# A change to a kernel

A Trainium2 kernel in raw Bass. Each change is traced through the code before it is run; then its result is given, and at the end why.

## The inputs

From the reference program:

~~~python
kernel_name = 'mk_conv_attn_hybrid_d2_conv_nchw256_r2_608108'
~~~

The reference program's inputs, by name, type and shape:

~~~text
x: float32 [8, 128, 32, 32]
L0_conv_wq: float32 [16, 128]
L0_conv_bq: float32 [16]
L0_conv_wk: float32 [16, 128]
L0_conv_bk: float32 [16]
L0_conv_wv: float32 [128, 128]
L0_conv_bv: float32 [128]
L1_attn_g_in_w: float32 [384, 128]
L1_attn_g_in_b: float32 [384]
L1_attn_g_out_w: float32 [128, 128]
L1_attn_g_out_b: float32 [128]
L1_attn_t_in_w: float32 [384, 128]
L1_attn_t_in_b: float32 [384]
L1_attn_t_out_w: float32 [128, 128]
L1_attn_t_out_b: float32 [128]
L1_attn_fus_w1: float32 [256, 256]
L1_attn_fus_b1: float32 [256]
L1_attn_fus_w2: float32 [128, 256]
L1_attn_fus_b2: float32 [128]
L1_attn_ffn_w1: float32 [256, 128]
L1_attn_ffn_b1: float32 [256]
L1_attn_ffn_w2: float32 [128, 256]
L1_attn_ffn_b2: float32 [128]
L1_attn_gn_g: float32 [128]
L1_attn_gn_b: float32 [128]
L1_attn_fn_g: float32 [128]
L1_attn_fn_b: float32 [128]
L1_ffn_gate_w: float32 [128, 8]
L1_ffn_gate_b: float32 [8]
L1_ffn_w1: float32 [8, 128, 512]
L1_ffn_b1: float32 [8, 512]
L1_ffn_w2: float32 [8, 512, 128]
L1_ffn_b2: float32 [8, 128]
~~~

## The kernel

This version passes the check below. Parts that the changes do not touch are left out, as marked.

~~~python
from contextlib import ExitStack
import numpy as np
import concourse.bass as bass
from concourse import mybir
F32 = mybir.dt.float32
BF16 = mybir.dt.bfloat16
U32 = mybir.dt.uint32
ALU = mybir.AluOpType
ACT = mybir.ActivationFunctionType
AX = mybir.AxisListType
P = 128
B = 8
N = 1024
C = 128
NT = N // P
HT = NT // 2
HN = N // 2
D = 16
HEADS = C // D
QH = 4
# ... lines 21 to 32 left out
KROWS = TERMS * D
KM = KROWS + 3
GROUPS = 2 * NT
TILES = GROUPS * QH
E = 8
CAP = (5 * B * N) // (4 * E)
# ... lines 39 to 48 left out
NORM_STEPS = 5
SCRATCH_LOADS = 2 * B + E * CT // NT
XT_CHUNKS = [(0, 512), (512, 512), (1024, 256)]
MASKED = -1.0e30
FIRST_CONV = ([("conv_exp", 0, j) for j in range(NT)]
              + [u for i in range(HT) for u in (("conv_exp", 1, 2 * i), ("conv_exp", 1, 2 * i + 1), ("conv_pv", i))]
# ... lines 55 to 61 stand in the diff
    + [u for h in range(2) for u in [("fuse1", 0, h), ("fuse1", 1, h), ("fuse2", h)]]
    + [u for h in range(2) for u in [("x1_channels", h), ("ffn1", 0, h), ("ffn1", 1, h), ("ffn2", h)]]
    + [("n2_channels", h) for h in range(2)] + [("logits",), ("ranks",)]
)
TAIL_TURN = {u: n for n, u in enumerate(TAIL_USES)}
TAIL_COUNT = (B - 1) * (len(TAIL_USES) + 2) + 2
END_USES = [("o_tokens", 0), ("o_channels", 1), ("o_tokens", 1), ("o_channels", 0), ("fuse1", 0), ("fuse1", 1),
            ("fuse2",), ("x1_channels",), ("ffn1", 0), ("ffn1", 1), ("ffn2",), ("n2_channels",), ("logits",),
# ... lines 70 to 76 stand in the diff
    "pv_group": [("pe", 1.0, 0.25)],
    "weights": [("sp", 3.0, 15.0), ("pe", 8.0, 0.2), ("dve", 8.0, 0.2), ("act", 0.1, 0.2)],
    "o_copy": [("act", 0.55, 0.2)],
    "max_tile": [("pe", 0.22, 0.22), ("dve", 0.6, 0.1)],
    "guard": [("dve", 1.3, 0.1), ("pe", 0.11, 0.3)],
    "guard_rows": [("dve", 0.2, 0.2), ("sp", 1.9, 3.5)],
# ... lines 83 to 102 left out
    "o_channels": [("pe", 0.45, 0.3), ("act", 0.54, 0.1)],
# ... lines 104 to 108 left out
    "local_out": [("dve", 2.3, 0.2)],
# ... lines 110 to 125 left out
    "logits": [("pe", 1.75, 0.3), ("dve", 1.75, 0.2)],
    "ranks": [("pe", 0.4, 0.3), ("act", 0.3, 0.2), ("dve", 4.2, 0.2)],
# ... lines 128 to 148 left out
EARLIER = {"head": 0.0, "maxima": 5.0, "scores": 0.0, "tail": 0.0, "local": 1.0}
# ... lines 150 to 156 left out
class Steps:
# ... lines 158 to 163 left out
    def add(self, chain, ahead, step, *before, banks=None, at=0.0):
        n = len(self.steps)
        deps = [(self.found[x], None) for x in before if x in self.found]
        held = None
        if banks:
            name, count = banks
            uses = self.uses.setdefault(name, [])
            if len(uses) >= count:
                held = uses[-count]
            uses.append(n)
        self.steps.append((chain, ahead, step, deps, held, at))
        self.found[ahead, step] = n
    def turns(self, banks):
        return {(self.steps[n][1], self.steps[n][2]): k for k, n in enumerate(self.uses[banks])}
    def plan(self):
        parts, before = [], []
        part_of, last_in, early, ready = {}, {}, [], []
        for n, (chain, ahead, step, deps, held, from_) in enumerate(self.steps):
            for k, (engine, time, arrives) in enumerate(PARTS[step[0]]):
# ... lines 183 to 198 left out
                before.append(b)
        way = [0.0] * len(parts)
        for k in reversed(range(len(parts))):
            way[k] += parts[k][1] + parts[k][2]
            for b in before[k]:
                way[b] = max(way[b], way[k])
        done, free, orders = {}, {}, {}
        opens, left = [[] for _ in parts], [len(b) for b in before]
        for k, b in enumerate(before):
# ... lines 208 to 210 left out
        while todo:
            at = {}
            for k in todo:
                at[k] = max([free.get(parts[k][0], 0.0), ready[k]] + [done[b] for b in before[k]])
# ... lines 215 to 223 left out
            orders.setdefault(engine, []).append(step)
            todo.remove(k)
            for x in opens[k]:
                left[x] -= 1
                if not left[x]:
# ... lines 229 to 235 stand in the diff
def head_a(s, a, ps=HEAD_PS):
    for h in range(2):
        s.add("head", a, ("conv_qk", h), (a, ("load_x",)), (a - 1, ("keep",)), banks=ps)
    split_of(s, a, 0, ("split_low0",), ("conv_qk", 1))
    s.add("split", a, ("conv_stacks",), (a, ("split_low0",)), (a - 1, ("conv_exp", 1, NT - 1)))
# ... lines 241 to 253 left out
def conv_exp(s, a, h, j, ps, *before):
    s.add("head", a, ("conv_exp", h, j), (a, ("conv_guard",)), (a, ("weights",)), (a - 1, ("split_low", 1)),
          *before, banks=ps)
# ... lines 257 to 261 left out
def conv_half(s, a, h, ps=HEAD_PS):
# ... lines 263 to 275 left out
def head_b(s, a, ps=HEAD_PS):
# ... lines 277 to 284 left out
    if a == B - 1:
        local_rows(s, a, ps)
def maxima(s, a, quad):
    for t in range(TILES):
        s.add("maxima", a, ("max_tile", quad, t), (a, ("key_stacks", quad)),
              (a, ("query_stacks", quad, t // (TILES // 2))), banks=MAX_PS)
    s.add("maxima", a, ("guard", quad), (a, ("max_tile", quad, TILES - 1)), banks=MAX_PS)
    s.add("maxima", a, ("guard_rows", quad), (a, ("guard", quad)),
          (a, ("guard_rows", 0)) if quad else (a - 1, ("guard_rows", 1)))
def scores(s, a, quad):
# ... lines 295 to 301 left out
    for n in range(TILES):
        s.add("scores", a, ("score_tile", quad, n), (a, ("guard_rows", quad)), (a, ("pv_group", quad, n // QH - 2)),
              banks=SCORE_PS)
# ... lines 305 to 307 left out
def local_attention(s, a):
    for g in range(NT // 2):
        s.add("local", a, ("local_dot", g), (a, ("local_out", g - 1)) if g else (a - 1, ("local_out", NT // 2 - 1)),
# ... lines 311 to 313 left out
        s.add("local", a, ("local_out", g), (a, ("local_sum", g)), (a - 1, ("o_channels", 1, 1)))
def tail_a(s, a):
    for q in range(QUADS):
        for h in range(2):
            s.add("tail", a, ("o_tokens", q, h), (a, ("o_copy", q, h)), banks=TAIL_PS)
    s.add("tail", a, ("recall",), (a, ("keep",)), (a - 1, ("store_t2",)))
    for w in range(2):
        for h in range(2):
            s.add("tail", a, ("o_channels", w, h), (a, ("o_tokens", 1, 1)),
                  *([(a, ("local_out", NT // 2 - 1))] if w else []), banks=TAIL_PS)
    s.add("tail", a, ("bias",), (a, ("recall",)))
def tail_b(s, a):
    def hidden(name, h, *before):
        for m in range(2):
            s.add("tail", a, (name, m, h), *before, (a, (name, 0, h) if m else (name, 1, h - 1)), banks=TAIL_PS)
    def normed(name, after):
        for h in range(2):
            s.add("tail", a, ("stats_" + name, h), (a, (after, h)))
        for h in range(2):
            s.add("tail", a, ("norm_" + name, h), (a, ("stats_" + name, h)),
                  *([(a - 1, ("route",))] if name == "t2" else []))
            if name == "u":
                s.add("tail", a, ("affine_u", h), (a, ("norm_u", h)))
    for h in range(2):
        hidden("fuse1", h, (a, ("o_channels", 1, 1)))
        s.add("tail", a, ("fuse2", h), (a, ("fuse1", 1, h)), (a, ("bias",)), (a - 1, ("store_t2",)), banks=TAIL_PS)
    normed("u", "fuse2")
    for h in range(2):
        s.add("tail", a, ("x1_channels", h), (a, ("norm_u", h)), banks=TAIL_PS)
        hidden("ffn1", h, (a, ("x1_channels", h)))
        s.add("tail", a, ("ffn2", h), (a, ("ffn1", 1, h)), (a, ("affine_u", h)), banks=TAIL_PS)
    normed("v", "ffn2")
    normed("t2", "norm_v")
    s.add("tail", a, ("store_t2",), (a, ("norm_v", 1)))
    for h in range(2):
        s.add("tail", a, ("n2_channels", h), (a, ("norm_t2", h)), banks=TAIL_PS)
    s.add("tail", a, ("logits",), (a, ("n2_channels", 1)), banks=TAIL_PS)
    s.add("tail", a, ("ranks",), (a, ("logits",)), banks=TAIL_PS)
    s.add("tail", a, ("route",), (a, ("ranks",)))
def stacks(s, a, quad):
    for h in range(2):
        s.add("queries", a, ("query_stacks", quad, h), (a, ("split_low", 1)),
              (a - 1, ("score_tile", quad, TILES // 2 * (h + 1) - 1)))
        if h == 0:
            n = 2 * a + quad - KEY_SLOTS
            s.add("keys", a, ("key_stacks", quad), (a, ("split_low", 2)), (n // 2, ("score_tile", n % 2, TILES - 1)))
def values(s, a):
    for h in range(2):
        s.add("tail", a, ("global_v", h), (a, ("a_channels", 1)), (a - 1, ("pv_group", 1, GROUPS - 1)), banks=TAIL_PS)
def end_of_half(s, a, h):
    chain, ps = f"end{h}", (f"end{h}", 2)
    def add(name, *args, ps=None, before=()):
        s.add(chain, a, ("end_" + name, h, *args), *before, banks=ps)
    def done(name, *args):
        return (a, ("end_" + name, h, *args))
    add("o_tokens", 0, ps=ps, before=[(a, ("o_copy", 0, h)), (a, ("guard_rows", 1)), (a, ("local_qkv", NT - 1))])
    add("o_channels", 1, ps=ps, before=[(a, ("local_out", NT // 2 - 1)), (a - 1, ("logits",))])
    add("o_tokens", 1, ps=ps, before=[(a, ("o_copy", 1, h))])
    add("o_channels", 0, ps=ps, before=[done("o_tokens", 0), done("o_tokens", 1), (a - 1, ("ffn1", 1, 1))])
    for m in range(2):
        add("fuse1", m, ps=ps, before=[done("o_channels", 0), done("o_channels", 1), (a - 1, ("ffn2", 1))])
    add("fuse2", ps=ps, before=[done("fuse1", 1), (a, ("bias",)), (a - 1, ("store_t2",)), (a - 1, ("norm_t2", 1))])
    add("stats", 0, before=[done("fuse2")])
    add("norm_u", before=[done("stats", 0)])
    add("affine_u", before=[done("norm_u")])
    add("x1_channels", ps=ps, before=[done("norm_u")])
    for m in range(2):
        add("ffn1", m, ps=ps, before=[done("x1_channels")])
    add("ffn2", ps=ps, before=[done("ffn1", 1), done("affine_u")])
    add("stats", 1, before=[done("ffn2")])
    add("centre", before=[done("ffn2")])
    add("norm_v", before=[done("stats", 1), done("centre"), (a, ("bias",))])
    add("store", before=[done("norm_v")])
    add("stats", 2, before=[done("norm_v")])
    add("norm_t2", before=[done("stats", 2), (a - 1, ("route",))])
    add("n2_channels", ps=ps, before=[done("norm_t2")])
    add("logits", ps=ps, before=[done("n2_channels")])
    add("ranks", ps=ps, before=[done("logits")] + ([(a, ("end_ranks", 0))] if h else []))
    for i in range(HT):
        add("route", i, before=[done("ranks")])
def all_steps():
# ... lines 395 to 407 left out
    for a in range(B):
        if a + 2 < B:
# ... lines 410 to 415 left out
        if a + 1 < B:
# ... lines 417 to 420 left out
        if a + 1 < B:
# ... lines 422 to 425 left out
        if a + 2 < B:
            head_a(s, a + 2)
            conv_half(s, a + 2, 0)
    s.add("tail", B - 1, ("recall",), (B - 1, ("keep",)), (B - 2, ("store_t2",)))
    s.add("tail", B - 1, ("bias",), (B - 1, ("recall",)))
    for h in range(2):
        end_of_half(s, B - 1, h)
    s.keep_from = (B - 1, ("pv_group", 1, GROUPS - 1))
    return s.plan(), s.turns("head")
def hybrid_kernel(nc, x, wq, bq, wk, bk, wv, bv, g_in_w, g_in_b, g_out_w, g_out_b, t_in_w, t_in_b, t_out_w,
# ... lines 436 to 439 left out
    parts_d = nc.dram_tensor("parts_d", [B, 3, 2 * D, N], BF16).ap()
    gparts_d = nc.dram_tensor("gparts_d", [B, 2, HEADS, 3, D, N], BF16).ap()
    kv_d = nc.dram_tensor("kv_d", [B, N + 2 * PAD, 2 * C], F32)
    kv_a = kv_d.ap()
    ql_d = nc.dram_tensor("ql_d", [B, N, C], F32).ap()
    kept_d = nc.dram_tensor("kept_d", [B, 2, P, NT, C], F32).ap()
    t2_d = nc.dram_tensor("t2_d", [B * N, C], F32).ap()
    rows_d = nc.dram_tensor("rows_d", [E * CAP, ROW], F32).ap()
    ctx = ExitStack()
    with ctx:
        def sb(name, shape, dt=F32):
            return ctx.enter_context(nc.sbuf_tensor(name, shape, dt))
        def sem(name):
            return ctx.enter_context(nc.semaphore(name))
# ... lines 454 to 460 stand in the diff
        identb = sb("identb", [P, P], BF16)
        ones = sb("ones", [P, P])
        tri = sb("tri", [P, P])
        lmask = sb("lmask", [P, NT, WIN, LH])
        experts = sb("experts", [P, E])
        warm = sb("warm", [P, 1])
# ... lines 467 to 511 left out
        prob = sb("prob", [P, 2, QH, HN])
# ... lines 513 to 554 left out
        x_e = prob[:, :, :, :].rearrange("p a b c -> p (a b c)")[:, 0:CAP]
# ... lines 556 to 565 left out
        end_ps = [[bank[k] for k in END_BANKS[h]] for h in range(2)]
# ... lines 567 to 586 left out
        head_free = [sem(f"head_free{k}") for k in range(len(EARLY_BANKS))]
# ... lines 588 to 607 left out
        exp_made = sem("exp_made")
# ... lines 609 to 618 left out
        tail_free = sem("tail_free")
# ... lines 620 to 673 left out
        def after(eng, s, count):
            if not isinstance(count, int) or count > 0:
                eng.wait_ge(s, count)
        def head_turn(b, use):
            return head_turns[b, use]
        def head_seat(b, use):
# ... lines 680 to 682 left out
            return 0, n - sum(EARLY_ON[1:])
        def head_fill(pe, b, use):
            k, n = head_seat(b, use)
            after(pe, head_free[k], n)
# ... lines 687 to 689 left out
        def head_read(eng, b, use):
            head_filled(eng, b, use)
            k, _ = head_seat(b, use)
            return early_ps[k], head_free[k]
        def head_done(eng, b, use):
            k, n = head_seat(b, use)
            after(eng, head_free[k], n + 1)
        def key_slot(b, quad):
            return k_stack[(QUADS * b + quad) % KEY_SLOTS]
        def max_at(n):
            half, m = n // (TILES // 2), n % (TILES // 2)
# ... lines 701 to 711 left out
        def conv_prob(b, h):
            if isinstance(b, int) and b == 0 and h == 1:
                return prob[:, :, :, :].rearrange("p a b c -> p (a b) c")
            return cprob[:, :, :]
        def tail_done(eng, b, use):
            after(eng, tail_free, tail_count(b, use) + 1)
        def tail_count(b, use):
            if use[0] == "global_v":
                return (0 if isinstance(b, int) and b == 0 else (b - 1) * (TAIL_TURNS + 2) + 2) + use[1]
# ... lines 721 to 734 left out
        EARLY_USES = head_turns[1, ("conv_pv", HT - 1)] + 1
        EARLY_ON = [len(range(k, EARLY_USES, len(EARLY_BANKS))) for k in range(len(EARLY_BANKS))]
# ... lines 737 to 768 left out
        def _(sp):
# ... lines 770 to 915 left out
            sp.wait_ge(rows_out, B * NT * 16)
# ... lines 917 to 929 left out
        def _(pool):
# ... lines 931 to 939 left out
            for m in (ident, identb):
# ... lines 941 to 946 left out
            made_here(pool.memset(ck_stack[KROWS:KM, :], 1.0))
# ... lines 948 to 952 left out
            for s in k_stack:
                made_here(pool.memset(s[KROWS:KM, :, :], 1.0))
# ... lines 955 to 973 left out
            def wide(i, n=HT):
                return (bc[:, i, :] if isinstance(i, int) else i)[:, None, :].to_broadcast([P, n, C])
# ... lines 976 to 1008 left out
            def local_dot(b, g):
                after(pool, kv_in, b * 128 + 32 * (g + 1))
                if not (isinstance(b, int) and b == 0 and g == 0):
                    after(pool, ol_made, b * 4 + g)
                for i in range(2):
                    m = pool.tensor_tensor(lprod[:, i, :, :], ql_tok[:, i, None, :].to_broadcast([P, WIN, C]),
                                           kv_win[:, i, :, 0:C], ALU.mult)
                m.then_inc(lprod_made, 1)
            def local_sum(b, g):
                after(pool, local_step, b * 28 + 7 * g + 7)
                for i in range(2):
                    m = pool.tensor_tensor(
                        lprod[:, i, :, :].rearrange("p w (h d) -> p w h d", d=LD),
                        ls[:, i, :, :, None].to_broadcast([P, WIN, LH, LD]),
# ... lines 1023 to 1074 left out
            pool.wait_ge(t2_out, (B - 1) * 16)
# ... lines 1076 to 1084 left out
        def _(pe):
            mm = nc.tensor.matmul
            def turn(dst, src, n=P, identity=None):
                return nc.tensor.transpose(dst, src, ident[0:n, 0:n] if identity is None else identity)
            def transpose_weight(i):
                if i >= MAX_BANKS:
                    pe.wait_ge(weights_used, i - MAX_BANKS + 1)
                _, _, r = NAT[i]
                turn(max_ps[i % MAX_BANKS][:, 0:r], nat[0:r, i * C:(i + 1) * C], r).then_inc(weights_filled, 1)
# ... lines 1094 to 1098 left out
            def weights(b):
# ... lines 1100 to 1104 left out
                for k, w in enumerate("gt"):
                    mm(bank[6 + k][:, 0:2 * C], nat[:, WO[w] * C:(WO[w] + 1) * C], f1T[k], start=True, stop=True)\
                        .then_inc(weights_filled, 1)
                for m in range(2):
                    for k, name in enumerate(("go", "to")):
                        last = mm(bank[2][:, m:m + 1], f1T[k][:, m * C:(m + 1) * C],
# ... lines 1111 to 1119 left out
            def conv_qk(b, h):
                ps, full = head_fill(pe, b, ("conv_qk", h))
                after(pe, x_in, (b + 1) * 16)
                mm(ps[0:2 * D, :], cqkT[:, :], x_cm[:, h * HN:(h + 1) * HN], start=True, stop=True).then_inc(full, 1)
            def conv_v(b, h):
                ps, full = head_fill(pe, b, ("conv_v", h))
                for i in range(HT):
                    last = mm(ps[:, i * C:(i + 1) * C], x_cm[:, (HT * h + i) * P:(HT * h + i + 1) * P], cvw[:, :],
                              start=True, stop=True)
                last.then_inc(full, 1)
            def conv_max(b, t):
# ... lines 1131 to 1134 left out
                mm(ps[:, :], cq_stack[0:KROWS, i * P:(i + 1) * P], ck_stack[0:KROWS, j * HN:(j + 1) * HN],
                   start=True, stop=True).then_inc(full, 1)
            def conv_guard(b):
                ps, full = head_fill(pe, b, ("conv_guard",))
                if isinstance(b, int) and b == 0:
                    pe.wait_ge(consts_made, 2)
                after(pe, cguard_step, b * 6 + 6)
                turn(ps[:, :].bitcast(BF16)[0:3 * NT, 0:P], cneg_parts[:, :, :].rearrange("p s t -> p (s t)"),
                     identity=identb[:, :]).then_inc(full, 1)
            def conv_exp(b, h, j):
# ... lines 1145 to 1147 left out
                mm(ps[:, :], ck_stack[0:KM, j * P:(j + 1) * P], cq_stack[0:KM, h * HN:(h + 1) * HN],
                   start=True, stop=True).then_inc(full, 1)
            def conv_pv(b, i):
# ... lines 1151 to 1153 left out
                for j in range(NT):
                    last = mm(ps[:, 0:C + 1], conv_prob(b, i // HT)[:, j, (i % HT) * P:(i % HT + 1) * P], cv_tok[:, j, :],
# ... lines 1156 to 1163 left out
            def global_qk(b, w, h):
                ps, full = head_fill(pe, b, ("global_qk", w, h))
                head_done(pe, b, ("a_channels", h))
                mm(ps[:, :], gT[:, w, :], a_cm[:, h * HN:(h + 1) * HN], start=True, stop=True).then_inc(full, 1)
            def local_qkv(b, i):
                ps, full = head_fill(pe, b, ("local_qkv", i))
                head_done(pe, b, ("a_channels", 1))
                mm(ps[:, 0:3 * C], a_cm[:, i * P:(i + 1) * P], lT[:, :], start=True, stop=True).then_inc(full, 1)
            def global_v(b, h):
                tail_fill_at(b, ("global_v", h))
                head_done(pe, b, ("a_channels", 1))
                for i in range(HT):
                    last = mm(tail_ps[:, i * C:(i + 1) * C], a_cm[:, (HT * h + i) * P:(HT * h + i + 1) * P],
                              gT[:, 2, :], start=True, stop=True)
                last.then_inc(tail_full, 1)
            def max_fill(b, quad, n):
                used = b * 2 * (TILES + 1) + quad * (TILES + 1)
                if n >= MAX_BANKS:
                    after(pe, max_free, used + n - MAX_BANKS + 1)
                elif not (isinstance(b, int) and b == 0 and quad == 0):
                    last = [k for k in range(TILES + 1) if max_bank(k) == max_bank(n)][-1]
                    after(pe, max_free, used - TILES + last)
            def max_tile(b, quad, n):
# ... lines 1187 to 1189 left out
                if n % (TILES // 2) == 0:
                    after(pe, queries_in[quad][n // (TILES // 2)], (b + 1) * 3 * 16)
                h, i, j = max_at(n)
                mm(max_ps[max_bank(n)][:, :], q_stack[quad][0:KROWS, h, i * P:(i + 1) * P],
                   key_slot(b, quad)[0:KROWS, h, j * HN:(j + 1) * HN], start=True, stop=True).then_inc(max_full, 1)
            def guard(b, quad):
                max_fill(b, quad, TILES)
                after(pe, guard_step, b * 12 + quad * 6 + 6)
                turn(max_ps[max_bank(TILES)][:, :].bitcast(BF16)[0:3 * QH * NT, 0:P],
# ... lines 1199 to 1213 stand in the diff
                after(pe, exp_made, b * 2 * TILES + quad * TILES + g * QH + QH)
                if j == 0:
                    after(pe, o_copied, b * 4 + quad * 2 + half)
                if quad == 0 and g == 0:
                    tail_done(pe, b, ("global_v", 1))
                for h in range(QH):
                    last = mm(o_ps[CG * h:CG * (h + 1), :], v_tok[:, j, quad * QH + h, :], prob[:, g % 2, h, :],
                              start=(j == 0), stop=(j == NT - 1))
                last.then_inc(pv_made, 1)
            def o_tokens(b, quad, h):
                tail_fill_at(b, ("o_tokens", quad, h))
                after(pe, o_copied, b * 4 + quad * 2 + h + 1)
                for i in range(HT):
                    last = turn(tail_ps[:, i * P:(i + 1) * P], o_raw[:, quad, h, i * P:(i + 1) * P])
                last.then_inc(tail_full, 1)
            def tail_fill_at(b, use):
                after(pe, tail_free, tail_count(b, use))
            def o_channels(b, w, h):
                tail_fill_at(b, ("o_channels", w, h))
                if w == 1 and h == 0:
                    after(pe, ol_made, (b + 1) * 4)
                for i in range(HT):
                    t = HT * h + i
                    src = og_tok[:, t, :, :, :].rearrange("p q h d -> p (q h d)") if w == 0 else ol_tok[:, t, :]
                    last = turn(tail_ps[:, i * P:(i + 1) * P], src)
                last.then_inc(tail_full, 1)
            def fuse1(b, m, h):
                tail_fill_at(b, ("fuse1", m, h))
                for k, w in enumerate((fgT, flT)):
                    last = mm(tail_ps[:, :], w[:, m * C:(m + 1) * C], y_cm[:, k, h * HN:(h + 1) * HN],
                              start=(k == 0), stop=(k == 1))
                last.then_inc(tail_full, 1)
            def second(b, use, h, w, count):
                tail_fill_at(b, use)
                after(pe, hid_made, count)
                for i in range(HT):
                    t = HT * h + i
                    for k in range(2):
                        last = mm(tail_ps[:, i * C:(i + 1) * C], hid[:, k, t * P:(t + 1) * P], w[:, k, :],
# ... lines 1253 to 1258 left out
            def x1_channels(b, h):
                tail_fill_at(b, ("x1_channels", h))
                after(pe, normed, b * 6 + h + 1)
                for i in range(HT):
                    last = turn(tail_ps[:, i * P:(i + 1) * P], x1[:, HT * h + i, :])
                last.then_inc(tail_full, 1)
            def ffn1(b, m, h):
                tail_fill_at(b, ("ffn1", m, h))
                mm(tail_ps[:, :], n1T[:, m * C:(m + 1) * C], y_cm[:, 0, h * HN:(h + 1) * HN],
                   start=True, stop=True).then_inc(tail_full, 1)
            def n2_channels(b, h):
                tail_fill_at(b, ("n2_channels", h))
                after(pe, normed, b * 6 + 4 + h + 1)
                for i in range(HT):
                    last = turn(tail_ps[:, i * P:(i + 1) * P], rows[:, HT * h + i, 0:C])
                last.then_inc(tail_full, 1)
            def logits(b):
                tail_fill_at(b, ("logits",))
                for i in range(NT):
                    last = mm(tail_ps[:, i * E:(i + 1) * E], y_cm[:, 1, i * P:(i + 1) * P], gate[:, :],
                              start=True, stop=True)
                last.then_inc(tail_full, 1)
            def ranks(b):
                tail_fill_at(b, ("ranks",))
                after(pe, route_step, b * ROUTE_STEPS + ONEHOT_STEP)
                oh = onehot[:, :, :].rearrange("p t e -> p (t e)")
                mm(tail_ps[:, 0:NT * E], tri[:, :], oh, start=True, stop=True)
                mm(tail_ps[:, NT * E:2 * NT * E], ones[:, :], oh, start=True, stop=True).then_inc(tail_full, 1)
            def end_fill(h, *use):
                n = END_TURN[use]
                if n >= 2:
# ... lines 1290 to 1295 stand in the diff
            def end_o_tokens(b, h, quad):
                ps, full = end_fill(h, "o_tokens", quad)
                pe.wait_ge(o_copied, b * 4 + quad * 2 + h + 1)
                for i in range(HT):
                    last = turn(ps[:, i * P:(i + 1) * P], o_raw[:, quad, h, i * P:(i + 1) * P])
                last.then_inc(full, 1)
            def end_o_channels(b, h, w):
                ps, full = end_fill(h, "o_channels", w)
# ... lines 1304 to 1313 left out
            def end_fuse1(b, h, m):
                ps, full = end_fill(h, "fuse1", m)
                end_done(pe, h, "o_channels", 1)
                mm(ps[:, :], flT[:, m * C:(m + 1) * C], y_cm[:, 1, h * HN:(h + 1) * HN], start=True, stop=False)
                end_done(pe, h, "o_channels", 0)
                mm(ps[:, :], fgT[:, m * C:(m + 1) * C], y_cm[:, 0, h * HN:(h + 1) * HN], start=False, stop=True)\
                    .then_inc(full, 1)
            def end_second(h, use, w, count):
                ps, full = end_fill(h, use)
                pe.wait_ge(end_hid[h], count)
                for i in range(HT):
                    t = HT * h + i
                    for k in range(2):
                        last = mm(ps[:, i * C:(i + 1) * C], hid[:, k, t * P:(t + 1) * P], w[:, k, :],
# ... lines 1328 to 1337 left out
            def end_ffn1(b, h, m):
                ps, full = end_fill(h, "ffn1", m)
                end_done(pe, h, "x1_channels")
                mm(ps[:, :], n1T[:, m * C:(m + 1) * C], y_cm[:, 0, h * HN:(h + 1) * HN],
# ... lines 1342 to 1350 left out
            def end_logits(b, h):
                ps, full = end_fill(h, "logits")
                end_done(pe, h, "n2_channels")
                for i in range(HT):
                    last = mm(ps[:, i * E:(i + 1) * E], y_cm[:, 1, (HT * h + i) * P:(HT * h + i + 1) * P], gate[:, :],
                              start=True, stop=True)
                last.then_inc(full, 1)
            def end_ranks(b, h):
                ps, full = end_fill(h, "ranks")
                pe.wait_ge(end_routing[h], ONEHOT_STEP)
                oh = onehot[:, HT * h:HT * h + HT, :].rearrange("p t e -> p (t e)")
# ... lines 1362 to 1370 stand in the diff
                          conv_guard=conv_guard, conv_exp=conv_exp, conv_pv=conv_pv, a_channels=a_channels,
                          global_qk=global_qk, local_qkv=local_qkv, global_v=global_v, max_tile=max_tile,
                          guard=guard, score_tile=score_tile, pv_group=pv_group, o_tokens=o_tokens,
                          o_channels=o_channels, fuse1=fuse1, fuse2=fuse2, x1_channels=x1_channels, ffn1=ffn1,
                          ffn2=ffn2, n2_channels=n2_channels, logits=logits, ranks=ranks))
            end_keep_on(B - 1, KEEP_AT_END)
# ... lines 1377 to 1379 left out
            def expert_columns(e):
                pe.wait_ge(erows_in[e % 2], e // 2 * 16 + 16)
                for c, (lo, n) in enumerate(XT_CHUNKS):
                    if c == 2:
                        pe.wait_ge(ext_free, e * 3 + 1)
                    elif e:
                        pe.wait_ge(ext_free, e * 3 - (1 if c == 1 else 0))
                    for i in range(n // P):
                        last = turn(bank[c % 2][:, i * P:(i + 1) * P], rows_e[e % 2][:, lo // P + i, 0:C])
                    last.then_inc(ext_full, 1)
            def expert_hidden(e):
                pe.wait_ge(ew1_in[e % 2], e // 2 * 16 + 16)
                for f in range(FC):
                    for c, (lo, n) in enumerate(XT_CHUNKS):
# ... lines 1394 to 1398 left out
                        mm(bank[2 + u % 4][:, 0:n], w1_e[e % 2][:, f * P:(f + 1) * P], x_e[:, lo:lo + n],
                           start=True, stop=True).then_inc(eh_full, 1)
            def expert_result(e):
                pe.wait_ge(ew2_in[e % 2], e // 2 * 16 + 16)
                for c, (lo, n) in enumerate(XT_CHUNKS):
# ... lines 1404 to 1407 left out
                    for i in range(n // P):
                        for f in range(FC):
                            last = mm(bank[6 + u % 2][:, i * C:(i + 1) * C], hid_e[f][:, lo + i * P:lo + (i + 1) * P],
# ... lines 1411 to 1419 left out
            with pe.Fori(0, 2 * B // ENDS) as r:
                for k in range(ENDS):
                    pe.wait_ge(fin_in[k], r * 16 + 16)
                    pe.wait_ge(fin_made[k], r)
                    for i in range(HT):
                        last = turn(bank[k][:, i * P:(i + 1) * P], fin_tok[k][:, i, :])
                    last.then_inc(fin_full[k], 1)
        @block.scalar
        def _(act):
# ... lines 1429 to 1435 left out
            def x_tokens(b, h):
                ps, free = head_read(act, b, ("x_tokens", h))
                if h == 0 and not (isinstance(b, int) and b == 0):
# ... lines 1439 to 1464 left out
            def conv_exp(b, h, j):
                ps, free = head_read(act, b, ("conv_exp", h, j))
                if j == 0 and not (isinstance(b, int) and b == 0):
# ... lines 1468 to 1470 left out
                nc.scalar.activation(conv_prob(b, h)[:, j, :], ps[:, :], ACT.Exp).then_inc(free, 1)
            def a_channels(b, h):
                ps, free = head_read(act, b, ("a_channels", h))
                if h == 0 and not (isinstance(b, int) and b == 0):
# ... lines 1475 to 1499 left out
            def norm_t2(b, h):
                if h == 0 and not (isinstance(b, int) and b == 0):
                    after(act, rows_out, b * NT * 16)
                tail_normalise(b, 4 + h, x1[:, half(h), :], rows[:, half(h), :])
            def score_tile(b, quad, n):
                after(act, score_full, b * 2 * TILES + quad * TILES + n + 1)
# ... lines 1506 to 1512 stand in the diff
                    tail_done(act, b - 1, ("o_tokens", quad, h))
                to(o_raw[:, quad, h, :], o_ps[:, :]).then_inc(o_copied, 1)
            def local_max(b, g):
                after(act, local_step, b * 28 + 7 * g + 4)
                nc.scalar.activation(ls[:, :, :, :], ls[:, :, :, :], ACT.Exp, scale=float(1.0 / np.sqrt(LD)))\
# ... lines 1518 to 1520 left out
            def o_channels(b, w, h):
                tail_wait(b, ("o_channels", w, h))
                to(y_cm[:, w, h * HN:(h + 1) * HN], tail_ps[:, :]).then_inc(tail_free, 1)
            def silu(b, use, count, bias):
                tail_wait(b, use)
                if not (isinstance(b, int) and b == 0 and count == 0):
                    after(act, hid_made, b * 8 + count)
                nc.scalar.activation(tanh_t[:, :], tail_ps[:, :], ACT.Tanh, bias=bias, scale=0.5)
                to(half_t[:, :], tail_ps[:, :], bias=bias, scale=0.5).then_inc(tail_free, 1)
# ... lines 1530 to 1533 left out
            def x1_channels(b, h):
                tail_wait(b, ("x1_channels", h))
                to(y_cm[:, 0, h * HN:(h + 1) * HN], tail_ps[:, :], scale=gn_cols[:, 0:1], bias=gn_cols[:, 1:2])\
                    .then_inc(tail_free, 1)
            def n2_channels(b, h):
                tail_wait(b, ("n2_channels", h))
                to(y_cm[:, 1, h * HN:(h + 1) * HN], tail_ps[:, :]).then_inc(tail_free, 1)
            def ranks(b):
                after(act, route_step, b * ROUTE_STEPS + 2)
                nc.scalar.activation(lge[:, :, :], lg[:, :, :], ACT.Exp).then_inc(lexpert, 1)
            def end_o_channels(b, h, w):
                ps, free = end_filled(act, h, "o_channels", w)
                tail_done(act, b - 1, ("logits",) if w else ("ffn1", 1, 1))
# ... lines 1547 to 1563 left out
            def end_ranks(b, h):
                t = slice(HT * h, HT * h + HT)
                act.wait_ge(end_routing[h], 2)
                nc.scalar.activation(lge[:, t, :], lg[:, t, :], ACT.Exp).then_inc(end_expert[h], 1)
            walk("act", dict(end_o_channels=end_o_channels, end_fuse1=end_fuse1, end_x1_channels=end_x1_channels,
# ... lines 1569 to 1571 left out
                           local_max=local_max, o_channels=o_channels, fuse1=fuse1, x1_channels=x1_channels, ffn1=ffn1,
                           n2_channels=n2_channels, ranks=ranks))
            def expert_columns(e):
                if e:
                    act.wait_ge(eh_full, e * FC * 3)
                for c, (lo, n) in enumerate(XT_CHUNKS):
                    act.wait_ge(ext_full, e * 3 + c + 1)
                    to(x_e[:, lo:lo + n], bank[c % 2][:, 0:n]).then_inc(ext_free, 1)
            def expert_hidden(e):
                for f in range(FC):
                    for c, (lo, n) in enumerate(XT_CHUNKS):
# ... lines 1583 to 1586 left out
                        nc.scalar.activation(hid_e[f][:, lo:lo + n], bank[2 + u % 4][:, 0:n], ACT.Relu,
# ... lines 1588 to 1593 left out
            with act.Fori(0, 2 * B // ENDS) as r:
                for k in range(ENDS):
                    act.wait_ge(fin_full[k], r + 1)
                    act.wait_ge(fin_out[k], r * 16)
                    to(fin_cm[k], bank[k][:, :]).then_inc(fin_made[k], 1)
# ... lines 1599 to 1601 left out
            for k in range(ENDS):
                act.wait_ge(fin_out[k], 2 * B // ENDS * 16)
        @block.vector
        def _(dve):
            v = nc.vector
            def copy_weight(i):
                name, _, r = NAT[i]
                dve.wait_ge(weights_filled, i + 1)
                v.tensor_copy(TARGET[name], max_ps[i % MAX_BANKS][:, 0:r]).then_inc(weights_used, 1)
            for i in range(FIRST):
                copy_weight(i)
            def weights(b):
# ... lines 1614 to 1616 left out
                for k, w in enumerate((fgT, flT)):
                    dve.wait_ge(weights_filled, n + 1 + k)
                    v.tensor_copy(w[:, :], bank[6 + k][:, 0:2 * C]).then_inc(weights_used, 1)
# ... lines 1620 to 1625 left out
                v.tensor_tensor(hcols[:, 5:7], bank[2][:, 0:2], cols[:, COL["fus0"]:COL["fus0"] + 2], ALU.add)\
# ... lines 1627 to 1644 left out
            def conv_v(b, h):
                ps, free = head_read(dve, b, ("conv_v", h))
                v.tensor_tensor(cv_tok[:, HT * h:HT * h + HT, 0:C], ps[:, :].rearrange("p (t c) -> p t c", c=C),
                                bc[:, BC["bv"], None, :].to_broadcast([P, HT, C]), ALU.add)\
# ... lines 1649 to 1665 left out
            def conv_guard(b):
                head_done(dve, b, ("conv_max", 2 * NT - 1))
                if isinstance(b, int) and b == 0:
# ... lines 1669 to 1686 left out
            def local_qkv(b, i):
                ps, free = head_read(dve, b, ("local_qkv", i))
                if not (isinstance(b, int) and b == 0 and i < 2):
# ... lines 1690 to 1693 left out
            def global_v(b, h):
# ... lines 1695 to 1697 left out
                v.tensor_tensor(v_tok[:, HT * h:HT * h + HT, :, 0:D],
                                tail_ps[:, :].rearrange("p (t h d) -> p t h d", h=HEADS, d=D),
                                bc[:, BC["gv"], :].rearrange("p (h d) -> p h d", d=D)[:, None, :, :]
                                .to_broadcast([P, HT, HEADS, D]), ALU.add).then_inc(tail_free, 1)
            def max_tile(b, quad, n):
                after(dve, max_full, b * 2 * (TILES + 1) + quad * (TILES + 1) + n + 1)
# ... lines 1704 to 1706 left out
            def guard(b, quad):
                u = b * 2 * (TILES + 1) + quad * (TILES + 1)
                after(dve, max_free, u + TILES)
                neg_parts(gmax[:, :, :, :].rearrange("p h t j -> p (h t) j"), gneg[:, :], grest[:, :], gneg_parts,
                          guard_step, b * 12 + quad * 6)
            def guard_rows(b, quad):
                after(dve, max_full, (b * 2 + quad + 1) * (TILES + 1))
# ... lines 1714 to 1717 left out
                v.tensor_copy(gneg_rows[:, :], max_ps[max_bank(TILES)][:, :].bitcast(BF16)[0:3 * QH * NT, 0:P])\
# ... lines 1719 to 1721 left out
            def o_tokens(b, quad, h):
                tail_wait(b, ("o_tokens", quad, h))
                ps = tail_ps[:, :].rearrange("p (t h c) -> p t h c", h=QH, c=CG)
# ... lines 1725 to 1727 left out
                v.tensor_tensor(og_tok[:, HT * h:HT * h + HT, quad, :, :], ps[:, :, :, 0:D],
                                grecip[:, :, :, None].to_broadcast([P, HT, QH, D]), ALU.mult)\
                    .then_inc(tail_free, 1)
            def local_max(b, g):
# ... lines 1732 to 1743 left out
                v.tensor_tensor(ls[:, :, :, :], ls[:, :, :, :], lmx[:, :, None, :].to_broadcast([P, 2, WIN, LH]),
                                ALU.subtract).then_inc(local_step, 1)
            def local_sum(b, g):
# ... lines 1747 to 1753 left out
                v.tensor_tensor(ls[:, :, :, :], ls[:, :, :, :], lsum[:, :, None, :].to_broadcast([P, 2, WIN, LH]),
                                ALU.mult).then_inc(local_step, 1)
            def local_out(b, g):
                after(dve, lpv_made, b * 4 + g + 1)
                if g == 0 and not (isinstance(b, int) and b == 0):
                    after(dve, tail_full, tail_count(b - 1, ("o_channels", 1, 1)) + 1)
# ... lines 1760 to 1769 left out
            def residual(b, use, h):
                tail_wait(b, use)
                t = slice(HT * h, HT * h + HT)
                v.tensor_tensor(x1[:, t, :], tail_ps[:, :].rearrange("p (t c) -> p t c", c=C), a_old[:, t, :],
                                ALU.add).then_inc(tail_free, 1)
# ... lines 1775 to 1795 left out
            def logits(b):
                tail_wait(b, ("logits",))
# ... lines 1798 to 1803 left out
                v.tensor_tensor(lg[:, :, :], tail_ps[:, 0:NT * E].rearrange("p (t e) -> p t e", e=E),
                                gate_bc[:, None, :].to_broadcast([P, NT, E]), ALU.add)\
                    .then_inc(tail_free, 1)
# ... lines 1807 to 1816 left out
            def ranks(b):
# ... lines 1818 to 1828 left out
                tail_wait(b, ("ranks",))
# ... lines 1830 to 1834 left out
                v.tensor_copy(cum[:, 0, :], cum[:, NT, :]).then_inc(tail_free, 1)
# ... lines 1836 to 1841 left out
            def end_o_tokens(b, h, quad):
# ... lines 1843 to 1846 left out
                v.tensor_tensor(og_tok[:, HT * h:HT * h + HT, quad, :, :], ps[:, :, :, 0:D],
                                end_grecip[h][:, :, :, None].to_broadcast([P, HT, QH, D]), ALU.mult).then_inc(free, 1)
# ... lines 1849 to 1966 left out
            for e in range(E):
# ... lines 1968 to 1975 left out
                for c, (lo, n) in enumerate(XT_CHUNKS):
# ... lines 1977 to 1980 left out
                    v.tensor_tensor(y, bank[6 + u % 2][:, 0:n].rearrange("p (t c) -> p t c", c=C),
                                    b2_e[k].to_broadcast([P, nt, C]), ALU.add).then_inc(ey_free, 1)
# ... lines 1983 to 2021 left out
~~~

## The check

Each version is built for the chip and then run in the instruction-level simulator with its race detector on. The run must end, and the outputs must be finite and agree with the reference within bounds. A version can fail by a data race, a semaphore race, a deadlock, NaN or inf, wrong values, a read of memory that it has not written, or a refusal by the build. The simulator fills memory that was never written with NaN and refuses most reads of bytes that still belong to an earlier tile.

## Change 1, to the kernel above

~~~diff
--- before.py
+++ after.py
@@ -55,7 +55,8 @@
               + [("conv_pv", i) for i in range(HT, NT)])
 EARLY_BANKS = [0, 4, 5]
 ENDS = 4
-MAX_BANKS = 3
+MAX_BANKS = 2
+SCORE_BANKS = 3
 TAIL_USES = (
     [("o_tokens", q, h) for q in range(QUADS) for h in range(2)]
     + [("o_channels", w, h) for w in range(2) for h in range(2)]
@@ -70,7 +71,8 @@
             ("ranks",)]
 END_TURN = {u: n for n, u in enumerate(END_USES)}
 END_READERS = [2 if u[0] in ("fuse1", "ffn1") else 1 for u in END_USES]
-END_BANKS = [(1, 2), (3, 0)]
+END_BANKS = [(1, 2), (7, 0)]
+KEEP_BANK = 3
 TAIL_TURNS = len(TAIL_USES)
 PARTS = {
     "score_tile": [("pe", 0.22, 0.22), ("act", 0.54, 0.1)],
@@ -229,7 +231,7 @@
                     todo.append(x)
         return orders
 HEAD_PS, EARLY_PS = ("head", 1), ("head", len(EARLY_BANKS))
-TAIL_PS, MAX_PS, SCORE_PS = ("tail", 1), ("max", 3), ("score", 2)
+TAIL_PS, MAX_PS, SCORE_PS = ("tail", 1), ("max", MAX_BANKS), ("score", SCORE_BANKS)
 def split_of(s, a, w, low, after):
     s.add("split", a, ("split", w), (a, after))
     s.add("split", a, low, (a, ("split", w)))
@@ -454,7 +456,7 @@
         bank = [ctx.enter_context(nc.psum_tensor(f"bank{i}", [P, HN], F32)) for i in range(8)]
         early_ps = [bank[k] for k in EARLY_BANKS]
         max_ps = bank[1:1 + MAX_BANKS]
-        score_ps = bank[4:6]
+        score_ps = bank[3:3 + SCORE_BANKS]
         o_ps = bank[6]
         tail_ps = bank[7]
         ident = sb("ident", [P, P])
@@ -1199,15 +1201,14 @@
                      gneg_parts[:, :, :].rearrange("p s t -> p (s t)"), identity=identb[:, :]).then_inc(max_full, 1)
             def score_tile(b, quad, n):
                 u = b * 2 * TILES + quad * TILES + n
-                if not (isinstance(b, int) and b == 0 and quad == 0 and n < 2):
-                    after(pe, exp_made, u - 1)
-                if isinstance(b, int) and b == 0 and quad == 0 and n < 2:
-                    after(pe, head_free[1 + n], EARLY_ON[1 + n])
+                after(pe, exp_made, u - SCORE_BANKS + 1)
+                if u in (1, 2):
+                    after(pe, head_free[u], EARLY_ON[u])
                 if n == 0:
                     after(pe, guard_in[quad], (b + 1) * 48)
                 g, h = n // QH, n % QH
                 half, j = g // NT, g % NT
-                mm(score_ps[n % 2][:, :], key_slot(b, quad)[0:KM, h, j * P:(j + 1) * P],
+                mm(score_ps[u % SCORE_BANKS][:, :], key_slot(b, quad)[0:KM, h, j * P:(j + 1) * P],
                    q_stack[quad][0:KM, h, half * HN:(half + 1) * HN], start=True, stop=True).then_inc(score_full, 1)
             def pv_group(b, quad, g):
                 half, j = g // NT, g % NT
@@ -1290,6 +1291,8 @@
                     end_done(pe, h, *END_USES[n - 2])
                 elif END_BANKS[h][n] == 0:
                     head_done(pe, B - 1, ("local_qkv", NT - 1))
+                elif END_BANKS[h][n] == 7:
+                    pe.wait_ge(tail_free, TAIL_COUNT)
                 else:
                     pe.wait_ge(max_free, B * 2 * (TILES + 1))
                 return end_ps[h][n % 2], end_full[h][n % 2]
@@ -1362,9 +1365,9 @@
                 mm(ps[:, 0:HT * E], tri[:, :], oh, start=True, stop=True)
                 mm(ps[:, HT * E:2 * HT * E], ones[:, :], oh, start=True, stop=True).then_inc(full, 1)
             def end_keep_on(b, count):
-                pe.wait_ge(tail_free, TAIL_COUNT)
+                pe.wait_ge(exp_made, B * 2 * TILES)
                 for _ in range(count):
-                    mm(tail_ps[:, :], identb[:, :], identb[:, None, :].to_broadcast([P, HT, P]), start=True, stop=True)
+                    mm(bank[KEEP_BANK][:, :], identb[:, :], identb[:, None, :].to_broadcast([P, HT, P]), start=True, stop=True)
             walk("pe", dict(end_keep_on=end_keep_on, end_o_tokens=end_o_tokens, end_o_channels=end_o_channels, end_fuse1=end_fuse1,
                           end_fuse2=end_fuse2, end_x1_channels=end_x1_channels, end_ffn1=end_ffn1, end_ffn2=end_ffn2,
                           end_n2_channels=end_n2_channels, end_logits=end_logits, end_ranks=end_ranks, weights=weights, x_tokens=x_tokens, conv_qk=conv_qk, conv_v=conv_v, conv_max=conv_max,
@@ -1506,7 +1509,7 @@
                 g, h = n // QH, n % QH
                 if h == 0 and not (isinstance(b, int) and b == 0 and quad == 0 and g < 2):
                     after(act, pv_made, b * 2 * GROUPS + quad * GROUPS + g - 1)
-                nc.scalar.activation(prob[:, g % 2, h, :], score_ps[n % 2][:, :], ACT.Exp).then_inc(exp_made, 1)
+                nc.scalar.activation(prob[:, g % 2, h, :], score_ps[(b * 2 * TILES + quad * TILES + n) % SCORE_BANKS][:, :], ACT.Exp).then_inc(exp_made, 1)
             def o_copy(b, quad, h):
                 after(act, pv_made, b * 2 * GROUPS + quad * GROUPS + (h + 1) * NT)
                 if not (isinstance(b, int) and b == 0):
~~~

### Trace

1. The hunks in order.
   - Constants: `MAX_BANKS` 3 to 2, `SCORE_BANKS = 3`.
   - `END_BANKS` second pair (3, 0) to (7, 0), and `KEEP_BANK = 3`.
   - Planner: max 2 banks, score 3 banks.
   - `score_ps` becomes bank[3:6].
   - PE `score_tile`: new `exp_made` threshold, `head_free[u]` wait for u in (1, 2), bank index `u % SCORE_BANKS`.
   - `end_fill`: new branch for bank 7 on `tail_free`.
   - `end_keep_on`: waits `exp_made`, writes bank 3.
   - ACT `score_tile`: matching bank index.

2. Bank map. `max_ps = bank[1:1 + MAX_BANKS]` is now banks 1 and 2; scores hold 3, 4, 5; `o_ps` 6; `tail_ps` 7; the head uses 0, and 4 and 5 early. Does anything else still use bank 3 before score tile 0? `transpose_weight` indexes `max_ps[i % MAX_BANKS]`, so banks 1 and 2. `weights` names bank[6 + k] and bank[2]. No printed line touches bank 3 earlier, so tile 0 needs no wait.

3. Weight transposes with two banks. Transposes i = 0, 1 go free; i = 2 waits `weights_used >= 1`, the copy of weight 0 out of the same bank; i = 3 waits 2. DVE reads `max_ps[i % MAX_BANKS]`, the same index. The bank[2] columns for `hcols` are guarded by lines left out at 1100 to 1104 and 1111 to 1119, so their count cannot be checked.

4. Max tiles. For n >= 2, `max_fill` waits `used + n - MAX_BANKS + 1`: n = 2 waits used + 1, n = 63 waits used + 62, the reader of tile 61. That is right for a rotation by `MAX_BANKS`. For n < 2 on later quads it searches `max_bank` for the last user. The body of `max_bank` is left out; both uses are written generically. The planner's `MAX_PS` count of 2 agrees.

5. Score rotation. TILES = 16 * 4 = 64, so u runs 0 to 1023. Tile u waits `exp_made >= u - 2`, which is the exp of tile u - 3, the previous tenant of bank 3 + u % 3.
   - u = 0, 1, 2 give counts -2, -1, 0, and `after` skips them.
   - u = 3 waits 1.
   - At b = 1, quad 0, n = 0, u = 128: bank 3 + 2 = 5, wait 126, which is the exp of tile 125 in bank 5.
   - Last, u = 1023: bank 3, wait 1021, tile 1020 in bank 3.

   ACT uses the same u in its index, so both sides agree even though 128 is not divisible by 3. `u in (1, 2)` and a list index need an integer b; `head_turns[b, use]` is a dictionary lookup over planned integers, which fits.

6. Early head banks. u = 1 is bank 4 = `EARLY_BANKS[1]` and waits `head_free[1]`; u = 2 is bank 5 and waits `head_free[2]`, with the counts of all early uses. Does the PE reach tile 2 before the early uses it waits for? Tile 2 is planned later than tile 1 in the chain. Tile 2 follows tile 1 in order; closed as far as printed.

7. `prob` slots. ACT still waits `pv_made` for group g - 2 before writing slot g % 2, and `pv_group` still waits for four exps. The third bank only lets the PE run one tile further ahead.

8. `end_keep_on`. It waits `exp_made >= 8 * 128 = 1024`, so every exp, including those that read bank 3, has finished before the filler matmuls write bank 3. No reader of the filler exists, and `END_BANKS` no longer contains 3. This one closes.

9. Bank 7 at the end. In half h = 1, use n = 0 (`o_tokens`, 0) now sits in bank 7 = `tail_ps`, and `end_fill` does `pe.wait_ge(tail_free, TAIL_COUNT)`. The count: global_v of batch 0 gives 2; batches 0 to 6 give TAIL_TURNS each; global_v of batches 1 to 7 gives 14. The sum is 7 * (TAIL_TURNS + 2) + 2, equal to `TAIL_COUNT`. Hence the wait covers the last tail reader, `ranks` of batch 6, and no PSUM race arises there.

10. Can that wait be met from where it stands on the PE queue? It demands that the PE matmuls of every tail use of batch 6, up to `ranks`, were issued before `end_o_tokens(7, 1, 0)`; an engine cannot pass its own blocked wait. The order is produced by `plan`, from dependencies listed in `end_of_half`: `add("o_tokens", 0, ps=ps, before=[(a, ("o_copy", 0, h)), (a, ("guard_rows", 1)), (a, ("local_qkv", NT - 1))])`. None names `(a - 1, ("ranks",))`. The bank resource is `("end1", 2)`, separate from `("tail", 1)`, so the planner does not see that the two share bank 7. `guard_rows` stood for the old max bank 3, and the diff leaves this line unchanged.

11. Does the timing model place it after `ranks` anyway? `end_o_tokens(7, 1, 0)` becomes ready with `o_copy(7, 0, 1)`, halfway through the score tiles of batch 7: 64 tiles at ACT 0.54 is about 35 units after batch 6's scores end, somewhat more with other ACT work. Tail 6 can only finish `o_tokens(6, 1, 1)` after batch 6's last `o_copy`. Then, through one bank, it runs four `o_channels` (0.45 + 0.3 + 0.54 + 0.1 = 1.39 each), four fuse1, two fuse2, two x1_channels, four ffn1, two ffn2, three norm rounds, two n2_channels, `logits` (1.75 + 0.3 + 1.75 + 0.2 = 4.0) and `ranks`, whose PE part follows the logits and the one-hot steps. The printed shares, with about two units for each unprinted use, come to about 50 or more. The planner would therefore probably place the end use ahead of some tail PE work. The existing edge `(a - 1, ("logits",))` on the following `o_channels` would be of little use if `o_tokens` always came after the tail.

12. If so, the PE stops at `tail_free >= TAIL_COUNT` while the matmuls whose readers would raise it are behind it. ACT and DVE then wait on `tail_full`, and nothing moves. The costs of several steps and the greedy choice are left out, so the order is inferred, not proved.

13. Forecast: bank rotation, counts and the keep-on move are consistent. The deciding fault is the new bank 7 wait, with no matching planner edge, most likely a PE queue that blocks on its own later work. A favourable plan order would let it pass.

Verdict before the run: it deadlocks (chance of passing: 30 in 100).

### Result

The version deadlocked.

~~~text
DeadlockException: Deadlock detected!
simulate(): machine quiescent with 9 timeline(s) still parked — deadlock:
  Core 0: PE waits for ACT, ACT waits for PE.
  The program has branches, so an instruction said to be still to come may never run.
  Core 0: PE is stuck at I-11135 (EventSemaphore, just before kernel.py:1090): tail_free (Sem154) is 194 and must be >= 198. ACT I-15992 (Activation, kernel.py:1433) would add 1, but comes 21 instructions after I-15959, where ACT is stuck; 3 more instructions would add to it.
  Core 0: ACT is stuck at I-15959 (Activation, kernel.py:1512): score_full (Sem142) is 962 and must be >= 963. PE I-11141 (Matmult, kernel.py:1211) would add 1, but comes 5 instructions after I-11135, where PE is stuck; 61 more instructions would add to it.
  Core 0: DVE is stuck at I-21292 (Reciprocal, kernel.py:1848): end_full10 (Sem173) is 0 and must be >= 1. PE I-11139 (Matmult, kernel.py:1090) would add 1, but comes 4 instructions after I-11135, where PE is stuck; 6 more instructions would add to it.
  Core 0: SP is stuck at I-1108 (DMACopy, kernel.py:894): end_t20 (Sem199) is 0 and must be >= 1. DVE I-21428 (TensorScalarPtr, kernel.py:1914) would add 1, but comes 85 instructions after I-21292, where DVE is stuck.
  Core 0: PL is stuck at I-2760 (EventSemaphore, just before kernel.py:987): stats2_made
~~~

## Trying a fix

Step 10 found it: PE holds in `end_fill` at `tail_free` 194 against `TAIL_COUNT` 198. Four tail readers remain, one being ACT I-15992 behind the `score_full` wait, whose matmul is behind PE's. The planner needs `ranks` of batch 6 before half 1's first bank 7 use.

~~~diff
--- before.py
+++ after.py
@@ -369,5 +369,6 @@
     def done(name, *args):
         return (a, ("end_" + name, h, *args))
-    add("o_tokens", 0, ps=ps, before=[(a, ("o_copy", 0, h)), (a, ("guard_rows", 1)), (a, ("local_qkv", NT - 1))])
+    add("o_tokens", 0, ps=ps, before=[(a, ("o_copy", 0, h)), (a, ("guard_rows", 1)), (a, ("local_qkv", NT - 1))]
+        + ([(a - 1, ("ranks",))] if h else []))
     add("o_channels", 1, ps=ps, before=[(a, ("local_out", NT // 2 - 1)), (a - 1, ("logits",))])
     add("o_tokens", 1, ps=ps, before=[(a, ("o_copy", 1, h))])
~~~

With the edge, the plan puts the first bank 7 use of half 1 behind `ranks` of batch 6, the last of the 198 increments, so the wait no longer blocks its own producers. Half 0 keeps its order. The risks are that the left-out lines of `plan` and `walk` treat the edge otherwise, or that the changed priorities expose another missing edge. Neither looks likely; banks and counts stay as they were. Chance of passing: 84 in 100.

The patched version passed the check.

The pass confirms that one planner edge lets the bank 7 wait be met; the patched version was not run on a chip. It cures the fault: the wait stays and the plan now respects it. Half 1's first use cannot start before batch 6's `ranks`, but the wait on bank 7 demands that order in any case. "Half 0 keeps its order" is not shown: a new edge also changes priorities in `plan`. The treatment of edges there rested on left-out lines.

## Why change 1 failed

The deciding rule: a PE wait cannot pass if any increment it counts depends on work behind it on the PE queue. `END_BANKS` and the new branch of `end_fill` set up such a wait. Before the change, bank 3 had a `max_free` wait that the `guard_rows` edge covered. A chip would hang too: the Trainium skill's page on debugging hangs lists unsatisfiable semaphore waits.

The trace in hindsight. The forecast was right, and by the true cause. Step 10 decided it: "the planner does not see that the two share bank 7". The message settles the doubt left in steps 11 and 12, whether the plan really puts the end use first: `tail_free` is 194, and the fills of the last three tail uses of batch 6 wait for 195, 196 and 197, so the PE had passed none of them when it stopped at the wait for 198. Step 11's "about 50 or more" rested on left-out costs and a guess of two units.

Step 12 is false in "ACT and DVE then wait on `tail_full`": ACT waits on `score_full` and DVE on `end_full10`. Step 9's sum, which gives 198, holds; steps 3, 4 and 6 leaned on left-out lines. The patched version passed, so the check met no second fault.

To carry over. When a change gives a use a bank owned by another chain in a planned instruction order, check that the planner's edges, directly or through other steps, put it after the last user that the new semaphore wait counts, because the wait alone blocks the in-order queue that holds that user.
